# A change to a kernel

A Trainium2 kernel in raw Bass. Each change is traced through the code before it is run; then its result is given, and at the end why.

## The inputs

From the reference program:

~~~python
kernel_name = 'mk_prb_d2_jaxref_r4_18b752'
~~~

The reference program's inputs, by name, type and shape:

~~~text
L0_attn_x: float32 [8, 512, 256]
L0_attn_W_DKV: float32 [256, 64]
L0_attn_W_UK: float32 [64, 256]
L0_attn_W_UV: float32 [64, 256]
L0_attn_W_UQ: float32 [256, 256]
L0_attn_W_O: float32 [256, 256]
L0_ffn_w1_w: float32 [1024, 256]
L0_ffn_w1_s: float32 [1024]
L0_ffn_w2_w: float32 [1024, 256]
L0_ffn_w2_s: float32 [1024]
L0_ffn_h1_w: float32 [1024, 1024]
L0_ffn_h1_s: float32 [1024]
L0_ffn_h2_w: float32 [1024, 1024]
L0_ffn_h2_s: float32 [1024]
L0_ffn_w3_w: float32 [256, 1024]
L0_ffn_w3_s: float32 [256]
L1_attn_Wqkv: float32 [768, 256]
L1_attn_Wout: float32 [256, 256]
L1_attn_Wpos: float32 [16, 4]
L1_attn_coeffs: float32 [4, 101]
L1_ffn_controller: float32 [256, 16, 4]
L1_ffn_f1: float32 [256, 16, 4, 64]
L1_ffn_f2: float32 [16, 4, 64, 256]
L1_ffn_bias: float32 [16, 4, 64]
~~~

## The kernel

This version passes the check below. Parts that the changes do not touch are left out, as marked.

~~~python
from contextlib import ExitStack
import numpy as np
import concourse.bass as bass
from concourse import mybir
F32 = mybir.dt.float32
F32R = mybir.dt.float32r
BF16 = mybir.dt.bfloat16
ALU = mybir.AluOpType
ACT = mybir.ActivationFunctionType
AX_X = mybir.AxisListType.X
P = 128
B, T, D = 8, 512, 256
KD = D // P
TT = T // P
H, HD = 16, 16
PAIRS = H // 2
QUADS = H // 4
HROWS = P // 2
LATENT = 64
HID = 1024
KH = HID // P
NE, ES, ESZ = 16, 4, 64
E = NE * ES
GROUPS = B * T // NE
RES, TAPS = 128, 101
NEG = -1.0e30
MIN_N = 256
PARTS = ((0, 1), (1, 0), (0, 0))
EPS = 1.0e-5
UW = 2 * T - P
class Tally:
    def __init__(self, sem, per=0, grant=0, unit=1):
        self.sem, self.per, self.grant, self.unit = sem, per * unit, grant * unit, unit
    def at(self, k, i=0):
        return i * self.per + (self.grant + k * self.unit)
def consts():
# ... lines 37 to 49 left out
    fir = np.where(n >= 0, ramp[np.clip(n, 0, RES - 1)], 0.0).astype(np.float32)
# ... lines 51 to 54 left out
    half = np.zeros((P, 2, 2, P), np.float32)
    for part in range(2):
        at = part * HROWS + row
        half[np.arange(P), part, 0, at] = 1.0
# ... lines 59 to 77 stand in the diff
        half, half_b = sb("half", [P, 2, 2, P]), sb("half_b", [P, 2, 2, P], BF16)
        c_low = cols[:, 3:4]
        names = ("q", "k", "v", "c")
        raw = {n: sb(f"raw_{n}", [P, KD, D]) for n in names}
# ... lines 82 to 87 left out
        xh, xl = sb("xh", [P, KD, T], F32R), sb("xl", [P, KD, T], F32R)
# ... lines 89 to 100 left out
        out_sb = sb("out_sb", [P, TT, D])
# ... lines 102 to 126 left out
        out_saved = sem("out_saved", 1, grant=1, unit=16)
# ... lines 128 to 198 left out
        def prob_of(n):
            g, j, pr = n // 8, n // 2 % 4, n % 2
            wide = max(T - j * P, MIN_N)
# ... lines 202 to 204 left out
        with nc.Block() as block:
            @block.sync
            def _(sp):
                def emit(kind, b, n, i):
# ... lines 209 to 216 left out
                    if kind == "stack":
# ... lines 218 to 221 left out
                        for pr in range(2):
                            src = parts[64 * (n % 2) + 32 * pr:64 * (n % 2) + 32 * pr + 32, n // 2].bitcast(F32)
                            for s, (first, step) in enumerate(((1, 1), (0, 2), (1, 2))):
                                sp.dma_start(stacks[s:P:4, :, 2 * n + pr].bitcast(F32),
                                             src[:, first:first + step + 1:step]).then_inc(stack_in[n].sem, 16)
# ... lines 227 to 233 left out
                sp.dma_start(x_in[:], x_d[0].rearrange("(t p) d -> p t d", p=P)).then_inc(x_loaded.sem, 16)
# ... lines 235 to 239 left out
                for dst, src in ((cols, c["c_cols"]), (half, c["c_half"])):
                    sp.dma_start(dst[:], src).then_inc(masks_in.sem, 16)
                for dst, src in w["place"]("v", raw["v"], dict(w["loads"])["v"]):
                    sp.dma_start(dst, src).then_inc(w_in["v"].sem, 16)
                sp.dma_start(raw_wo[:], w["wo"].rearrange("(k p) n -> p k n", p=P)).then_inc(w_in["o"].sem, 16)
                sp.wait_ge(blank.sem, 3)
# ... lines 246 to 251 stand in the diff
                    if kind == "ln_rstd":
                        wait(pool, eps_done, 1, b)
                        nc.gpsimd.tensor_tensor(rstd[:], var_eps[:], power[:], ALU.pow).then_inc(rstd_ready.sem, 1)
                    if kind == "x_low":
                        wait(pool, xh_ready, 1, b)
                        pool.tensor_tensor(xl[:], x_full[:], xh[:].bitcast(F32), ALU.subtract).then_inc(xl_ready.sem, 1)
# ... lines 258 to 265 left out
                    if kind == "prob":
                        g, j, pr, wide, q0 = prob_of(n)
# ... lines 268 to 276 left out
            def _(act):
# ... lines 278 to 294 left out
                def emit(kind, b, n, i):
# ... lines 296 to 313 left out
                    if kind == "prob":
                        g, j, pr, wide, q0 = prob_of(n)
# ... lines 316 to 318 left out
                        act.activation(prob[:, n // 2 % RING, 2 * pr:2 * pr + 2, j * P:T],
                                       slot(kind, n)[:, :, j * P - q0:wide], ACT.Exp).then_inc(p_exp.sem, 1)
# ... lines 321 to 324 left out
                    if kind == "mix_copy":
                        wait(act, mt_ps, 1, b)
                        wait(act, ml_ready, 1, b - 1)
# ... lines 328 to 341 stand in the diff
                    dve.wait_ge(w_high.sem, 2)
                    for twice in range(2):
                        cut = slice(twice * LATENT, (twice + 1) * LATENT)
                        dve.tensor_tensor(wc[:, 1, :, cut], raw["c"][:, :, 0:LATENT], wc[:, 0, :, cut].bitcast(F32),
                                          ALU.subtract).then_inc(w_ready.sem, 1)
                    dve.wait_ge(w_high.sem, 3)
                    dve.tensor_tensor(wq[:, 1], raw["q"][:], wq[:, 0].bitcast(F32), ALU.subtract).then_inc(w_ready.sem, 1)
# ... lines 349 to 351 left out
                def more_low_weights():
                    dve.wait_ge(w_high.sem, 5)
                    dve.tensor_tensor(wv[:, 1], raw["v"][:, 0], wv[:, 0].bitcast(F32), ALU.subtract).then_inc(w_ready.sem, 1)
# ... lines 355 to 420 left out
            def _(pe):
# ... lines 422 to 435 left out
                def emit(kind, b, n, i):
# ... lines 437 to 518 left out
                    if kind == "heads_turn":
                        out = claim(kind, n, i)
                        wait(pe, o_copied, 2 * n + 2, b)
                        for half in range(2):
                            for t in range(TT):
                                cut = slice(t * P, (t + 1) * P)
# ... lines 525 to 533 left out
                    if kind == "out":
# ... lines 535 to 540 left out
                                          [(mixt[:, q, k, t * P:(t + 1) * P], wo[:, p, k]) for k in range(KD)
                                           for p, q in PARTS])
# ... lines 543 to 556 stand in the diff
        bias = sb("bias", [P, H, UW])
# ... lines 558 to 562 left out
        xh, xl = sb("xh", [P, KD, T], F32R), sb("xl", [P, KD, T], F32R)
# ... lines 564 to 570 left out
        raw = {n: prob[:, 0, m].rearrange("p (k d) -> p k d", k=KD) for m, n in enumerate(names + ("o",))}
# ... lines 572 to 574 left out
        out_sb = sb("out_sb", [P, TT, D])
# ... lines 576 to 599 left out
        out_saved = sem("out_saved", 1, grant=1, unit=16)
# ... lines 601 to 680 left out
        with nc.Block() as block:
            @block.sync
            def _(sp):
                def load_bias(g):
                    for h in range(4 * g, 4 * g + 4):
                        rising = bass.AP(w["ext"].tensor, w["ext"].offset + h * 2 * T, [[1, P], [1, UW]])
# ... lines 687 to 717 left out
                sp.dma_start(x_in[:], x_d[0].rearrange("(t p) d -> p t d", p=P)).then_inc(x_loaded.sem, 16)
                for dst, src in ((power, c["c_pow"]), (ident, c["c_ident"])):
                    sp.dma_start(dst[:], src).then_inc(consts_in.sem, 16)
                for name, ap in w["loads"]:
                    for dst, src in w["place"](name, raw[name], ap):
                        sp.dma_start(dst, src).then_inc(w_in[name].sem, 16)
                sp.dma_start(raw["o"], w["wo"].rearrange("(k p) n -> p k n", p=P)).then_inc(w_in["o"].sem, 16)
# ... lines 725 to 727 left out
                    load_bias(g)
# ... lines 729 to 734 stand in the diff
                    if kind == "ln_rstd":
                        wait(pool, eps_done, 1, b)
                        nc.gpsimd.tensor_tensor(rstd[:], var_eps[:], power[:], ALU.pow).then_inc(rstd_ready.sem, 1)
                    if kind == "prob" and pooled(n):
                        if n % 8 == 0 and opening(b):
                            pool.wait_ge(bias_in[n // 8].sem, 16 * 4)
                        wait(pool, p_copied, added(n)[1], b)
                        add_bias(pool, n, probs(n)).then_inc(p_pooled.sem, 1)
                pool.memset(minus, -1.0).then_inc(blank.sem, 1)
                pool.memset(stacks[:, 1].bitcast(F32), 0.0).then_inc(blank.sem, 1)
                pool.wait_ge(consts_in.sem, 16 * 2)
                turns(pool, emit)
            @block.scalar
            def _(act):
                act.sem_inc(out_saved.sem, 16)
# ... lines 750 to 875 left out
            def _(pe):
# ... lines 877 to 891 left out
                def emit(kind, b, n, i):
# ... lines 893 to 955 left out
                    if kind == "heads_turn":
                        claim(SINGLE, 1, kind, n, i)
                        wait(pe, o_copied, n + 1, b)
                        for t in range(TT):
                            cut = slice(t * P, (t + 1) * P)
# ... lines 961 to 968 left out
                    if kind == "out":
# ... lines 970 to 976 left out
                                           for p, q in PARTS])
# ... lines 978 to 989 stand in the diff
        self.wpos, self.coeffs, self.fir = sb("wpos", list(wpos.shape)), sb("coeffs", list(coeffs.shape)), fir
        self.cw, self.ext = sb("cw", [TAPS, H]), ext
        self.loaded, self.saved = sem("t_loaded", unit=16).sem, sem("t_saved", unit=16).sem
# ... lines 993 to 1013 stand in the diff
class Layers:
    NAMES = ("w1", "w2", "h1", "h2", "w3")
    def __init__(self, nc, ctx, tag, low_too):
        self.low_too, self.tallies = low_too, []
        def sem(name, per=0, grant=0, unit=1):
            self.tallies.append(Tally(ctx.enter_context(nc.semaphore(f"{tag}_{name}")), per, grant, unit))
            return self.tallies[-1]
        self.sem = sem
        self.xt_in, self.x_in_s = sem("xt_in", 2, unit=16), sem("x_in_s", 2, unit=16)
        self.gu_ps, self.t_done, self.gate_done = sem("gu_ps", KH), sem("t_done", KH), sem("gate_done", KH)
# ... lines 1024 to 1026 left out
        self.out_saved = sem("out_saved", 1, grant=1, unit=16)
        self.half_gated = sem("half_gated", KH)
        if low_too:
            self.lo_in = [sem("lo_in0", 2 * KH + 1, unit=16), sem("lo_in1", 2 * KH, unit=16)]
            self.lo_used = sem("lo_used", 4 * KH + 1, grant=1)
    def pool_batch(self, pool, i, t):
        for n in range(3 * KH):
            layer, o = n // KH, n % KH
# ... lines 1035 to 1040 left out
    def act_batch(self, act, i, t, beside):
# ... lines 1042 to 1053 left out
        for n in range(KH, 3 * KH):
            layer, o = n // KH, n % KH
# ... lines 1056 to 1060 left out
    def dve_batch(self, dve, i, t, beside):
        for n in range(3 * KH):
            layer, o = n // KH, n % KH
# ... lines 1064 to 1072 left out
            else:
                dve.wait_ge(self.h_full.sem, self.h_full.at(n - KH + 1, i))
                dve.tensor_copy(t.hh[layer % 2][:, o], t.full[:, n % 2]).then_inc(self.h_hi.sem, 1)
            beside(n)
        dve.wait_ge(self.out_saved.sem, self.out_saved.at(0, i))
        for m in range(2):
            dve.wait_ge(self.o_ps.sem, self.o_ps.at(m + 1, i))
            dst = t.out_sb[:, 2 * m:2 * m + 2]
            dve.tensor_tensor(dst, t.outs[m][:].rearrange("p (t d) -> p t d", t=2),
                              t.out_s[:].unsqueeze(1).to_broadcast([P, 2, D]), ALU.mult).then_inc(self.scaled.sem, 1)
# ... lines 1083 to 1089 stand in the diff
                    ins = pe.matmul(out, *ps[k], start=first and k == 0, stop=last and k == len(ps) - 1,
                                    skip_group_check=True)
            return ins
        pe.wait_ge(self.xt_in.sem, self.xt_in.at(2, i))
        for o in range(KH):
            cut = slice(o * P, (o + 1) * P)
# ... lines 1096 to 1100 left out
            products(two, [[(t.hi[m][:, k, cut], t.xl[:, k]) for k in range(KD)] for m in ("w1", "w2")], True, False)
            if self.low_too:
                for s in range(2):
                    pe.wait_ge(self.lo_in[s].sem, self.lo_in[s].at(o + 1, i))
                products(two, [[(t.low[:, s, k], t.xh[:, k]) for k in range(KD)] for s in range(2)],
# ... lines 1106 to 1111 stand in the diff
            for k in ks:
                if o == 0:
                    pe.wait_ge(done.sem, done.at(layer * KH + k + 1, i))
                ins = pe.matmul(t.hidden[n % 4][:], t.hi[m][:, k, cut], src[layer % 2][:, k], start=first and k == 0,
                                stop=last and k == KH - 1, skip_group_check=True)
# ... lines 1117 to 1128 left out
        for layer in range(2):
# ... lines 1130 to 1146 left out
        def out_part(b, ks, src, done):
            cut = slice(b * P, (b + 1) * P)
# ... lines 1149 to 1155 left out
        def out_low_part(b):
            if self.low_too:
                cut = slice(b * P, (b + 1) * P)
                pe.wait_ge(self.lo_in[0].sem, self.lo_in[0].at(2 * KH + 1, i))
                last = products([t.outs[b // 2][:, (b % 2) * D:(b % 2 + 1) * D]],
                                [[(t.hh[0][:, k, cut], t.low_w3[:, k]) for k in range(KH)]], False, False)
                if b == TT - 1:
                    last.then_inc(self.lo_used.sem, 1)
# ... lines 1164 to 1173 left out
            out_low_part(b)
            out_part(b, range(KH), t.hl[0], self.h_lo).then_inc(self.o_ps.sem, 1)
# ... lines 1176 to 1233 stand in the diff
            if m in ("w1", "w2"):
                return ap.rearrange("(k p) n -> p k n", p=P)[:, :, bass.ds(i * P, P)], KD * P, KD
            if m == "w3":
                return ap[bass.ds(i * P, P)], D, 1
            return ap[bass.ds(i * P, P), half * HALF:(half + 1) * HALF], HALF, 1
# ... lines 1239 to 1254 stand in the diff
                        if u >= 2:
                            sp.wait_ge(compared.sem, compared.at(2 * (u - 1), i))
                        dst = raw[:, u % 2, 0:wide_]
                        if parts > 1:
                            dst = dst.rearrange("p (k n) -> p k n", k=parts)
                        sp.dma_start(dst, src).then_inc(piece_in[u % 2].sem, 16)
# ... lines 1261 to 1279 stand in the diff
            @block.gpsimd
            def _(pool):
                with pool.Fori(0, B) as i:
# ... lines 1283 to 1304 stand in the diff
                    for u in ((0, 1), (2,), (3,), (4,), (5,), (6,), (), ())[n - 2 * KH]:
                        act.wait_ge(piece_in[u % 2].sem, piece_in[u % 2].at(u // 2 + 1, i))
# ... lines 1307 to 1322 stand in the diff
                dve.memset(worst[:], 0.0).then_inc(worst_done.sem, 1)
                dve.wait_ge(s_in.sem, 16 * 6)
                dve.tensor_scalar(t.gate_s[:], t.gate_s[:], 0.5, None, ALU.mult).then_inc(s_done.sem, 1)
                dve.wait_ge(s_done.sem, 1)
                dve.tensor_tensor(t.both_s[:], t.gate_s[:], t.both_s[:], ALU.mult).then_inc(s_done.sem, 1)
                dve.wait_ge(s_done.sem, 2)
# ... lines 1329 to 1351 left out
                dve.tensor_reduce(top_of[:], psum[0][0:1, 0:P], AX_X, ALU.max).then_inc(found.sem, 1)
                dve.wait_ge(found.sem, 2)
                dve.tensor_scalar(flag[:], top_of[:], 0.0, None, ALU.is_gt).then_inc(found.sem, 1)
# ... lines 1355 to 1363 stand in the diff
        lo_made, raw_in, saved = g.sem("lo_made"), [g.sem(f"raw_in{j}", unit=16) for j in range(2)], \
            [g.sem(f"lo_saved{j}", unit=16) for j in range(2)]
        chunks = [(m, k) for m in names for k in range(deep[m])]
        STREAM = [(m, o) for o in range(KH) for m in ("w1", "w2")] + [("h1", o) for o in range(KH)] + \
                 [("h2", o) for o in range(KH)] + [("w3", 0)]
        lo_raw, lo = (t.x_in, t.attn), (t.tanh, t.gated)
# ... lines 1370 to 1375 left out
        with nc.Block() as block:
            @block.sync
            def _(sp):
                with sp.If(sp.value_load(flag[0:1, 0:1], min_val=0, max_val=1) == 1):
                    for n, (m, k) in enumerate(chunks):
                        if n >= 2:
                            sp.wait_ge(lo_made.sem, n - 1)
                        sp.dma_start(slot(lo_raw, n, m), w[m + "_w"][k * P:(k + 1) * P]).then_inc(raw_in[n % 2].sem, 16)
# ... lines 1384 to 1392 left out
                            sp.wait_ge(g.lo_used.sem, g.lo_used.at(n if m == "w3" else max(n - 1, 0), i))
# ... lines 1394 to 1403 left out
            def _(pool):
                with pool.If(pool.value_load(flag[0:1, 0:1], min_val=0, max_val=1) == 1):
                    with pool.Fori(0, B) as i:
                        g.pool_batch(pool, i, t)
            @block.scalar
            def _(act):
                with act.If(act.value_load(flag[0:1, 0:1], min_val=0, max_val=1) == 1):
                    for n, (m, k) in enumerate(chunks):
                        act.wait_ge(lo_made.sem, n + 1)
                        act.dma_start(lo_d[m][k * P:(k + 1) * P], slot(lo, n, m)).then_inc(saved[n % 2].sem, 16)
                    with act.Fori(0, B) as i:
                        g.act_batch(act, i, t, nothing)
            @block.vector
            def _(dve):
                with dve.If(dve.value_load(flag[0:1, 0:1], min_val=0, max_val=1) == 1):
                    dve.sem_inc(g.lo_used.sem, 1)
                    dve.sem_inc(g.out_saved.sem, 16)
                    for n, (m, k) in enumerate(chunks):
                        dve.wait_ge(raw_in[n % 2].sem, 16 * (n // 2 + 1))
                        if n >= 2:
                            dve.wait_ge(saved[n % 2].sem, 16 * (n // 2))
                        dve.tensor_tensor(slot(lo, n, m), slot(lo_raw, n, m), t.hi[m][:, k].bitcast(F32), ALU.subtract)\
                           .then_inc(lo_made.sem, 1)
                    with dve.Fori(0, B) as i:
                        g.dve_batch(dve, i, t, nothing)
            @block.tensor
            def _(pe):
# ... lines 1431 to 1437 stand in the diff
    front(0, 0)
    for t in range(TT):
        middle(0, 0, t)
    for s in range(2):
        front(s + 1, (s + 1) % 2)
        back(s, s, after(s + 1, (s + 1) % 2))
    with eng.Fori(1, B // 2 - 1) as i:
        for s in range(2):
            front(i * 2 + (s + 1), (s + 1) % 2)
            back(i * 2 + s, s, after(i * 2 + (s + 1), (s + 1) % 2))
# ... lines 1448 to 1454 stand in the diff
        tallies = []
        def sem(name, per=0, grant=0, unit=1):
            tallies.append(Tally(ctx.enter_context(nc.semaphore(f"s_{name}")), per, grant, unit))
            return tallies[-1]
        G = P // NE
        ident, tie, parity, group = sb("ident", [P, P]), sb("tie", [P, T]), sb("parity", [P, T]), sb("group", [P, G])
        w_raw, w_low = sb("w_raw", [P, KD, E]), sb("w_low", [P, KD, P], F32R)
        w_high = sb("w_high", [P, KD, P], F32R)
        xh, xl = sb("xh", [P, 2, KD, T], F32R), sb("xl", [P, 2, KD, T], F32R)
# ... lines 1464 to 1471 left out
        xt_in = [sem(f"xt_in{s}", 2, unit=16) for s in range(2)]
# ... lines 1473 to 1491 left out
        def slot_wait(eng, tally, k, b, s):
            if isinstance(b, int):
                if tally.at(k, b // 2) > 0:
                    eng.wait_ge(tally.sem, tally.at(k, b // 2))
            else:
                eng.wait_ge(tally.sem, b * (tally.per // 2) + (tally.at(k) - s * (tally.per // 2)))
        def chosen(n, b):
# ... lines 1499 to 1502 left out
        with nc.Block() as block:
            @block.sync
            def _(sp):
                def front(b, s):
                    if isinstance(b, int) and b == 1:
                        first.load(sp)
                    wait(sp, lg_ps, -1, b)
                    sp.dma_start(xh[:, s].bitcast(F32), xh_d[b]).then_inc(xt_in[s].sem, 16)
                    sp.dma_start(xl[:, s].bitcast(F32), xl_d[b]).then_inc(xt_in[s].sem, 16)
# ... lines 1512 to 1517 stand in the diff
                    slot_wait(pool, xn_in[s], 1, b, s)
                    wait(pool, th_ready, 1, b)
                    wait(pool, sel_ps, 2 * TT, b - 2)
                    pool.tensor_tensor(tl[:, s], xn[:, s], th[:, s].bitcast(F32), ALU.subtract).then_inc(tl_ready.sem, 1)
                def back(b, s, after):
                    wait(pool, perm_ready, 1, b)
                    if not isinstance(b, int) or b >= 2:
# ... lines 1525 to 1527 left out
                    pool.dma_start(pt_d[b], picks[:, s]).then_inc(pt_saved[s].sem, 16)
# ... lines 1529 to 1533 left out
            def _(act):
                act.dma_start(w_raw[:], controller.rearrange("(k p) n -> p k n", p=P)).then_inc(w_in.sem, 16)
                for dst, src in ((tie, "c_tie"), (group, "c_group"), (ident, "c_ident"), (parity, "c_parity")):
                    act.dma_start(dst[:], c[src]).then_inc(consts_in.sem, 16)
                def front(b, s):
                    slot_wait(act, xn_in[s], 1, b, s)
                    wait(act, sel_ps, 2 * TT, b - 2)
                    act.activation(th[:, s], xn[:, s], ACT.Copy).then_inc(th_ready.sem, 1)
                def back(b, s, after):
                    for n in range(2 * TT):
                        if n not in BY_DVE:
                            wait(act, sel_ps, n + 1, b)
                            act.activation(chosen(n, b), picked(n), ACT.Copy)\
                               .then_inc(copied["act"].sem, 1)
                skewed(act, front, nothing, back)
            @block.vector
            def _(dve):
# ... lines 1551 to 1557 left out
                def front(b, s):
# ... lines 1559 to 1621 left out
class Turns:
    R, TURNS = 2, E // 4
    def __init__(self, nc, ctx, f1, f2, bias):
        def sb(name, shape):
            return ctx.enter_context(nc.sbuf_tensor(f"e_{name}", shape, F32))
        def sem(name, per=0, unit=1):
            return Tally(ctx.enter_context(nc.semaphore(f"e_{name}")), per, 0, unit)
        self.f1, self.f2, self.bias = f1, f2, bias
        self.bias_raw, self.bias_sb = sb("bias_raw", [P, E]), sb("bias", [P, E // 2])
        self.w1, self.w2 = [sb("w1_0", [P, KD, self.R * P])], [sb("w2_0", [P, self.R, D])]
        self.bias_in, self.bias_ready = sem("bias_in", unit=16), sem("bias_ready")
        self.w1_in, self.w2_in = ([sem(f"{n}_in{s}", 1, unit=16) for s in range(2)] for n in ("w1", "w2"))
    def more(self, nc, ctx):
        for n, tiles, shape in (("w1", self.w1, [P, KD, self.R * P]), ("w2", self.w2, [P, self.R, D])):
            tiles.append(ctx.enter_context(nc.sbuf_tensor(f"e_{n}_1", shape, F32)))
# ... lines 1637 to 1644 left out
    def load(self, sp):
        for a in range(2):
            sp.dma_start(self.bias_raw[a * ESZ:(a + 1) * ESZ, :], self.bias).then_inc(self.bias_in.sem, 16)
        self.load_w1(sp, 0)
        self.load_w2(sp, 0)
# ... lines 1650 to 1655 left out
def apply(nc, sel, first, pt_d, x_d, attn_d, out_d, c):
    with ExitStack() as ctx:
        def sb(name, shape, dt=F32):
            return ctx.enter_context(nc.sbuf_tensor(f"e_{name}", shape, dt))
        def sem(name, per=0, unit=1):
            return Tally(ctx.enter_context(nc.semaphore(f"e_{name}")), per, 0, unit)
# ... lines 1662 to 1664 left out
        w1, w2 = first.w1, first.w2
        inner, ident = sb("inner", [P, 2, GROUPS]), sb("ident", [P, P])
        rows, picks = sb("rows", [P, 2, C, D]), sb("picks", [P, 2, T])
        x_in, attn, out_sb = sb("x_in", [P, 2, TT, D]), sb("attn", [P, 2, TT, D]), sb("out_sb", [P, 2, TT, D])
# ... lines 1669 to 1675 left out
        saved = [sem(f"saved{s}", 1, unit=16) for s in range(2)]
# ... lines 1677 to 1693 left out
        with nc.Block() as block:
            @block.sync
            def _(sp):
                def load_sums(b):
                    s = b % 2
                    sp.dma_start(picks[:, s], pt_d[b]).then_inc(picks_in[s].sem, 16)
                    for dst, src in ((x_in, x_d), (attn, attn_d)):
                        sp.dma_start(dst[:, s], src[b].rearrange("(t p) d -> p t d", p=P)).then_inc(sums_in[s].sem, 16)
                sp.dma_start(ident[:], c["c_ident"]).then_inc(ident_in.sem, 16)
# ... lines 1703 to 1717 left out
            def _(pool):
                for b in range(B):
                    wait(pool, sums_in[b % 2], 32 * (b // 2 + 1))
                    pool.tensor_tensor(x_in[:, b % 2], x_in[:, b % 2], attn[:, b % 2], ALU.add).then_inc(added.sem, 1)
            @block.scalar
            def _(act):
                def hidden(v):
                    wait(act, in_ps, v + 1)
                    wait(act, out_ps, v - 1)
                    act.activation(inner[:, v % 2], in_banks[v % 2][:, 0:GROUPS], ACT.Relu,
                                   bias=first.bias_sb[:, v:v + 1]).then_inc(inner_ready.sem, 1)
                def output(v):
                    wait(act, out_ps, v + 1)
                    act.activation(place(0, v), out_bank(0, v), ACT.Copy).then_inc(placed[0].sem, 1)
                act.wait_ge(first.bias_ready.sem, 2)
                late(hidden, output)
                for u in range(TILES):
                    wait(act, turned[0], u + 1)
                    wait(act, sum_ps, u - 1)
                    act.activation(rows[:, u % 2, 0:C // 2], turned_rows(0, u), ACT.Copy).then_inc(rows_ready[0].sem, 1)
# ... lines 1738 to 1760 left out
            def _(pe):
# ... lines 1762 to 1772 left out
                def output(v):
# ... lines 1774 to 1779 left out
                    for k in range(KD):
                        for a in range(2):
                            half = slice(a * ESZ, (a + 1) * ESZ)
# ... lines 1783 to 1788 left out
                def turn(u):
                    for half in range(2):
# ... lines 1791 to 1799 left out
                        ins.then_inc(turned[half].sem, 1)
                def total(u):
# ... lines 1802 to 1804 left out
                    for half in range(2):
                        wait(pe, rows_ready[half], u + 1)
# ... lines 1807 to 1814 left out
                for u in range(TILES):
                    if u + 1 < TILES:
# ... lines 1817 to 1833 stand in the diff
        "L1_attn_Wpos", "L1_attn_coeffs", "L1_ffn_controller", "L1_ffn_f1", "L1_ffn_f2", "L1_ffn_bias"]
# ... lines 1835 to 1838 left out
def program(nc, a, out, c):
    def scratch(name, shape, dt=F32):
        return nc.dram_tensor(name, shape, dt, kind=SCRATCH).ap()
    xh_d, xl_d = scratch("xh", [B, P, KD, T]), scratch("xl", [B, P, KD, T])
    attn_d = scratch("attn", [B, T, D])
# ... lines 1844 to 1850 left out
    x1_d, ext_d = scratch("x1", [B, T, D]), scratch("ext", [H, 2 * T])
    lo_d = {m: scratch(f"lo_{m}", list(a[f"L0_ffn_{m}_w"].shape)) for m in ("w1", "w2", "h1", "h2", "w3")}
# ... lines 1853 to 1859 left out
    w1 = {"loads": [(name, wqkv[:, n * D:(n + 1) * D]) for n, name in enumerate("qkv")],
          "wo": a["L1_attn_Wout"], "place": place1, "ext": ext_d}
    attention(nc, "l1", 1, x1_d, attn1_d, yh_d, yl_d, yn_d, w1, c)
    pt_d, inter_d = scratch("pt", [B, P, T]), scratch("inter", [GROUPS, E, D])
    with nc.sbuf_tensor("sel", [P, KD, E, GROUPS], F32) as sel:
# ... lines 1865 to 1888 left out
~~~

## The check

Each version is built for the chip and then run in the instruction-level simulator with its race detector on. The run must end, and the outputs must be finite and agree with the reference within bounds. A version can fail by a data race, a semaphore race, a deadlock, NaN or inf, wrong values, a read of memory that it has not written, or a refusal by the build. The simulator fills memory that was never written with NaN and refuses most reads of bytes that still belong to an earlier tile.

## Change 1, to the kernel above

~~~diff
--- before.py
+++ after.py
@@ -59,19 +59,20 @@
         half[:, part, 1] = np.where(np.arange(P)[None, :] > at[:, None], NEG, 0.0)
     return {"c_half": half, "c_parity": odd, "c_flip": np.ascontiguousarray(np.eye(P, dtype=np.float32)[::-1]), "c_ident": np.eye(P, dtype=np.float32), "c_cols": cols, "c_mask": mask, "c_fir": fir,
             "c_tie": tie, "c_group": group, "c_pow": np.full((P, TT), -0.5, np.float32)}
-def clear(nc, tallies):
-    with nc.Block() as block:
-        @block.sync
-        def _(sp):
-            for tally in tallies:
-                sp.sem_clear(tally.sem)
-def latent_attention(nc, x_d, out_d, xh_d, xl_d, w, c):
+def clears(sp, tallies):
+    numbers = sorted(tally.sem.num for tally in tallies)
+    first = 0
+    for n in range(1, len(numbers) + 1):
+        if n == len(numbers) or numbers[n] != numbers[n - 1] + 1:
+            sp.sem_clear(range(numbers[first], numbers[n - 1] + 1))
+            first = n
+def latent_attention(nc, x_d, out_d, xh_d, xl_d, w, c, sems, front):
     with ExitStack() as ctx:
         def sb(name, shape, dt=F32):
             return ctx.enter_context(nc.sbuf_tensor(f"l0_{name}", shape, dt))
         tallies = []
         def sem(name, per=0, grant=0, unit=1):
-            tallies.append(Tally(ctx.enter_context(nc.semaphore(f"l0_{name}")), per, grant, unit))
+            tallies.append(Tally(sems.enter_context(nc.semaphore(f"l0_{name}")), per, grant, unit))
             return tallies[-1]
         STEPS, LAG, RING = 32, 13, 4
         ident, cols, power = sb("ident", [P, P]), sb("cols", [P, 4]), sb("power", [P, TT])
@@ -246,6 +247,7 @@
                 sp.dma_start(stacks[HROWS - 1:P:HROWS, 1].bitcast(F32), minus).then_inc(keyed.sem, 16)
                 turns(sp, emit)
                 sp.wait_ge(x_saved.sem, x_saved.at(2, B - 1))
+                front.load(sp)
             @block.gpsimd
             def _(pool):
                 def emit(kind, b, n, i):
@@ -328,14 +330,17 @@
                         act.copy(mix_full[:], slot("mix_turn", 0)[:]).then_inc(mt_full.sem, 1)
                     if kind == "out":
                         wait(act, out_saved, 1, b - 1)
+                        if isinstance(b, int) and b == B - 1:
+                            front.round(act)
                         wait(act, out_ps, 1, b)
                         act.copy(out_sb[:].rearrange("p (a t) d -> p a (t d)", a=2), slot(kind, 0)[:])\
                            .then_inc(out_ready.sem, 1)
                     if kind == "store":
                         wait(act, out_ready, 1, b)
-                        act.dma_start(out_d[b].rearrange("(t p) d -> p t d", p=P), out_sb[:]).then_inc(out_saved.sem, 16)
+                        last = isinstance(b, int) and b == B - 1
+                        act.dma_start(out_d[b].rearrange("(t p) d -> p t d", p=P), out_sb[:])\
+                           .then_inc(front.attn_saved.sem if last else out_saved.sem, 16)
                 turns(act, emit)
-                act.wait_ge(out_saved.sem, out_saved.at(1, B - 1))
             @block.vector
             def _(dve):
                 def low_weights():
@@ -543,14 +548,14 @@
                         ins.then_inc(out_ps.sem, 1)
                 pe.wait_ge(consts_in.sem, 16 * 2)
                 turns(pe, emit)
-        clear(nc, tallies)
-def biased_attention(nc, x_d, out_d, xh_d, xl_d, xn_d, w, c):
+    return tallies
+def biased_attention(nc, x_d, out_d, xh_d, xl_d, xn_d, w, c, sems, used):
     with ExitStack() as ctx:
         def sb(name, shape, dt=F32):
             return ctx.enter_context(nc.sbuf_tensor(f"l1_{name}", shape, dt))
         tallies = []
         def sem(name, per=0, grant=0, unit=1):
-            tallies.append(Tally(ctx.enter_context(nc.semaphore(f"l1_{name}")), per, grant, unit))
+            tallies.append(Tally(sems.enter_context(nc.semaphore(f"l1_{name}")), per, grant, unit))
             return tallies[-1]
         STEPS, LAG, RING, TAKEN = 32, 12, 4, 3
         ident, power = sb("ident", [P, P]), sb("power", [P, TT])
@@ -729,6 +734,7 @@
                 turns(sp, emit)
                 sp.wait_ge(x_saved.sem, x_saved.at(2, B - 1))
                 sp.wait_ge(xn_saved.sem, xn_saved.at(1, B - 1))
+                clears(sp, used)
             @block.gpsimd
             def _(pool):
                 def emit(kind, b, n, i):
@@ -978,12 +984,7 @@
                         ins.then_inc(out_ps.sem, 1)
                 pe.wait_ge(consts_in.sem, 16 * 2)
                 turns(pe, emit)
-        clear(nc, tallies)
-def attention(nc, tag, layer, x_d, out_d, xh_d, xl_d, xn_d, w, c):
-    if layer == 0:
-        latent_attention(nc, x_d, out_d, xh_d, xl_d, w, c)
-    else:
-        biased_attention(nc, x_d, out_d, xh_d, xl_d, xn_d, w, c)
+    return tallies
 class BiasTable:
     def __init__(self, nc, sb, sem, wpos, coeffs, ext_d, c, banks, fir, ext):
         self.sources, self.ext_d, self.banks = (wpos, coeffs, c["c_fir"]), ext_d, banks
@@ -993,21 +994,25 @@
         self.cw_ps, self.cw_ready, self.ext_ps, self.ext_ready = \
             (sem(f"t_{n}").sem for n in ("cw_ps", "cw_ready", "ext_ps", "ext_ready"))
     def load(self, eng):
-        for dst, src in zip((self.wpos, self.coeffs, self.fir), self.sources):
+        for dst, src in zip((self.wpos, self.coeffs), self.sources):
             eng.dma_start(dst[:], src).then_inc(self.loaded, 16)
+    def load_fir(self, eng):
+        eng.dma_start(self.fir, self.sources[2]).then_inc(self.loaded, 16)
     def store(self, eng):
         eng.wait_ge(self.ext_ready, 2)
-        eng.dma_start(self.ext_d, self.ext[:]).then_inc(self.saved, 16)
-    def products(self, pe):
+        eng.dma_start(self.ext_d, self.ext).then_inc(self.saved, 16)
+    def first_product(self, pe):
         pe.wait_ge(self.loaded, 16 * 3)
         pe.matmul(self.banks[0][0:TAPS, 0:H], self.coeffs[:], self.wpos[:], start=True, stop=True).then_inc(self.cw_ps, 1)
+    def products(self, pe):
         pe.wait_ge(self.cw_ready, 1)
         for n in range(2):
             pe.matmul(self.banks[1 + n][0:H, :], self.cw[:], self.fir[:, n * T:(n + 1) * T], start=True, stop=True)\
               .then_inc(self.ext_ps, 1)
-    def copies(self, act):
+    def first_copy(self, act):
         act.wait_ge(self.cw_ps, 1)
         act.activation(self.cw[:], self.banks[0][0:TAPS, 0:H], ACT.Copy).then_inc(self.cw_ready, 1)
+    def copies(self, act):
         for n in range(2):
             act.wait_ge(self.ext_ps, n + 1)
             act.activation(self.ext[:, n * T:(n + 1) * T], self.banks[1 + n][0:H, :], ACT.Copy).then_inc(self.ext_ready, 1)
@@ -1083,7 +1088,7 @@
             dve.wait_ge(self.added.sem, self.added.at(1, i))
             dve.wait_ge(self.scaled.sem, self.scaled.at(m + 1, i))
             dve.tensor_tensor(dst, t.x_in[:, 2 * m:2 * m + 2], dst, ALU.add).then_inc(self.out_done.sem, 1)
-    def pe_batch(self, pe, i, t, parts_there):
+    def pe_batch(self, pe, i, t, parts_there, beside=None):
         def products(outs_, pairs, first, last):
             for k in range(len(pairs[0])):
                 for out, ps in zip(outs_, pairs):
@@ -1106,6 +1111,8 @@
                          False, False).then_inc(self.lo_used.sem, 2)
             products(two, [[(t.hi[m][:, k, cut], t.xh[:, k]) for k in range(KD)] for m in ("w1", "w2")],
                      False, True).then_inc(self.gu_ps.sem, 1)
+            if beside:
+                beside(o)
         def part(n, ks, src, done, first, last):
             layer, o = n // KH, n % KH
             m, cut = ("h1", "h2")[layer], slice(o * P, (o + 1) * P)
@@ -1176,58 +1183,91 @@
 class Tiles:
     pass
 FULL_PASS = ExitStack()
-def ffn(nc, x_d, attn_d, xh_d, xl_d, out_d, w, c, lo_d, bias):
+class Front:
+    CH, HALF = 1024, HID // 2
+    WIDE = {"w1": HID, "w2": HID, "h1": HID, "h2": HID, "w3": D}
+    DEEP = {"w1": KD, "w2": KD, "h1": KH, "h2": KH, "w3": KH}
+    BLOCKS = [(m, half) for half in range(2) for m in ("w1", "w2")] + [(m, k) for m in ("h1", "h2") for k in range(KH)] + \
+             [("w3", half) for half in range(2)]
+    EARLY = 4
+    def __init__(self, nc, ctx, sems, x_d, attn_d, xh_d, xl_d, out_d, w, c, lo_d, bias):
+        def sb(name, shape, dt=F32):
+            return ctx.enter_context(nc.sbuf_tensor(f"f_{name}", shape, dt))
+        self.w, self.ident_d, self.xh_d, self.xl_d = w, c["c_ident"], xh_d, xl_d
+        t = self.t = Tiles()
+        t.xh, t.xl = sb("xh", [P, KD, T], F32R), sb("xl", [P, KD, T], F32R)
+        self.raw = sb("raw", [P, 2, self.CH])
+        t.hi = {m: sb(f"hi_{m}", [P, KD, HID], F32R) for m in ("w1", "w2")}
+        t.gate_s, t.both_s, t.h1_s, t.h2_s = (sb(n, [P, KH]) for n in ("gate_s", "both_s", "h1_s", "h2_s"))
+        t.out_s, self.ident = sb("out_s", [P, D]), sb("ident", [P, P])
+        f = self.f = Layers(nc, sems, "f", False)
+        self.s_in, self.made, self.attn_saved = f.sem("s_in", unit=16), f.sem("made"), f.sem("attn_saved", unit=16)
+        self.block_in = [f.sem(f"block_in{j}", unit=16) for j in range(2)]
+    def cut_of(self, n, whole):
+        m, k = self.BLOCKS[n]
+        if m in ("w1", "w2"):
+            return whole[:, :, k * self.HALF:(k + 1) * self.HALF]
+        return whole[:, k * KH // 2:(k + 1) * KH // 2] if m == "w3" else whole[:, k]
+    def block_raw(self, n):
+        deep = {"w1": KD, "w2": KD, "w3": KH // 2}.get(self.BLOCKS[n][0], 1)
+        return self.raw[:, n % 2] if deep == 1 else self.raw[:, n % 2].rearrange("p (k n) -> p k n", k=deep)
+    def load_x(self, sp, b):
+        sp.dma_start(self.t.xh[:].bitcast(F32), self.xh_d[b]).then_inc(self.f.xt_in.sem, 16)
+        sp.dma_start(self.t.xl[:].bitcast(F32), self.xl_d[b]).then_inc(self.f.xt_in.sem, 16)
+    def load_block(self, sp, n):
+        if n >= 2:
+            sp.wait_ge(self.made.sem, n - 1)
+        source = self.w[self.BLOCKS[n][0] + "_w"].rearrange("(k p) n -> p k n", p=P)
+        sp.dma_start(self.block_raw(n), self.cut_of(n, source)).then_inc(self.block_in[n % 2].sem, 16)
+    def make(self, act, n):
+        act.wait_ge(self.block_in[n % 2].sem, 16 * (n // 2 + 1))
+        act.activation(self.cut_of(n, self.t.hi[self.BLOCKS[n][0]]), self.block_raw(n), ACT.Copy).then_inc(self.made.sem, 1)
+    def load(self, sp):
+        t, w = self.t, self.w
+        self.load_x(sp, 0)
+        for n in range(2):
+            self.load_block(sp, n)
+        for dst, src in ((self.ident, self.ident_d), (t.gate_s, w["w1_s"]), (t.both_s, w["w2_s"]), (t.h1_s, w["h1_s"]),
+                         (t.h2_s, w["h2_s"])):
+            sp.dma_start(dst[:], src).then_inc(self.s_in.sem, 16)
+        s3 = w["w3_s"]
+        sp.dma_start(t.out_s[:], bass.AP(s3.tensor, s3.offset, [[0, P], [1, D]])).then_inc(self.s_in.sem, 16)
+        for n in range(2, self.EARLY + 2):
+            self.load_block(sp, n)
+    def round(self, act):
+        for n in range(self.EARLY):
+            self.make(act, n)
+def layers(nc, x_d, attn_d, xh_d, xl_d, out_d, w, c, lo_d, bias, front, used):
     with ExitStack() as ctx:
         def sb(name, shape, dt=F32):
             return ctx.enter_context(nc.sbuf_tensor(f"f_{name}", shape, dt))
-        names = Layers.NAMES
-        wide = {"w1": HID, "w2": HID, "h1": HID, "h2": HID, "w3": D}
-        deep = {"w1": KD, "w2": KD, "h1": KH, "h2": KH, "w3": KH}
-        t = Tiles()
-        t.hi = {m: sb(f"hi_{m}", [P, deep[m], wide[m]], F32R) for m in names}
-        t.gate_s, t.both_s, t.h1_s, t.h2_s = (sb(n, [P, KH]) for n in ("gate_s", "both_s", "h1_s", "h2_s"))
-        t.out_s = sb("out_s", [P, D])
+        names, wide, deep, HALF, BLOCKS = Layers.NAMES, front.WIDE, front.DEEP, front.HALF, front.BLOCKS
+        t, f, raw, ident = front.t, front.f, front.raw, front.ident
+        for m in ("h1", "h2", "w3"):
+            t.hi[m] = sb(f"hi_{m}", [P, deep[m], wide[m]], F32R)
         t.low = sb("low", [P, 2, KH, P], F32R)
         t.low_w3 = t.low[:].rearrange("p s k n -> p (s k n)").rearrange("p (k n) -> p k n", k=KH)
         psum = [ctx.enter_context(nc.psum_tensor(f"f_ps{j}", [P, T], F32)) for j in range(8)]
         t.gates, t.ups, t.hidden, t.outs = psum[0:2], psum[2:4], psum[4:6] + psum[2:4], psum[6:8]
-        t.xh, t.xl = sb("xh", [P, KD, T], F32R), sb("xl", [P, KD, T], F32R)
         t.x_in, t.attn, t.out_sb = sb("x_in", [P, TT, D]), sb("attn", [P, TT, D]), sb("out_sb", [P, TT, D])
         t.tanh, t.gated, t.full = (sb(n, [P, 2, T]) for n in ("tanh", "gated", "full"))
         t.hh = [sb(f"hh{j}", [P, KH, T], F32R) for j in range(2)]
         t.hl = [sb(f"hl{j}", [P, KH, T], F32R) for j in range(2)]
-        ident, flag = sb("ident", [P, P]), sb("flag", [1, 1], mybir.dt.int32)
-        CH, HALF = 1024, HID // 2
-        raw = sb("raw", [P, 2, CH])
+        flag = sb("flag", [1, 1], mybir.dt.int32)
         rounded, junk = sb("rounded", [P, HALF], F32R), sb("junk", [P, HALF])
-        BLOCKS = [(m, half) for half in range(2) for m in ("w1", "w2")] + [(m, k) for m in ("h1", "h2") for k in range(KH)] + \
-                 [("w3", half) for half in range(2)]
         PIECES = (("w1", 0), ("w2", 0), ("w3", 0), ("h1", 0), ("h1", 1), ("h2", 0), ("h2", 1))
         peaks, worst = sb("peaks", [P, 2, len(PIECES)]), sb("worst", [P, 2, len(PIECES)])
         worst_of, top_of = sb("worst_of", [P, 1]), sb("top_of", [1, 1])
-        f = Layers(nc, ctx, "f", False)
-        s_in, s_done, made = f.sem("s_in", unit=16), f.sem("s_done"), f.sem("made")
-        block_in = [f.sem(f"block_in{j}", unit=16) for j in range(2)]
+        s_in, made = front.s_in, front.made
+        s_done = f.sem("s_done")
         piece_in = [f.sem(f"piece_in{j}", per, unit=16) for j, per in enumerate((4, 3))]
         p_rounded, compared = f.sem("p_rounded", len(PIECES)), f.sem("compared", 2 * len(PIECES))
         worst_done, found, worst_ps, held = f.sem("worst_done", 1, grant=1), f.sem("found"), f.sem("worst_ps"), f.sem("held")
-        table = BiasTable(nc, sb, f.sem, *bias, c, psum[1:4],
-                          t.tanh[0:TAPS].rearrange("p k n -> p (k n)"), t.gated[0:H].rearrange("p k n -> p (k n)"))
+        table = BiasTable(nc, sb, f.sem, *bias, c, [psum[4], psum[4], psum[5]],
+                          t.out_sb[0:TAPS].rearrange("p k n -> p (k n)"), t.attn[0:H].rearrange("p k n -> p (k n)"))
         needs = {("gate", 0): 2, ("gate", 1): 4, ("h1", 0): 4 + KH, ("h2", 0): 4 + 2 * KH, ("w3", 0): len(BLOCKS)}
         def parts_there(pe, what, half):
             pe.wait_ge(made.sem, needs[what, half])
-        def block_of(n):
-            m, k = BLOCKS[n]
-            ap = w[m + "_w"]
-            if m in ("w1", "w2"):
-                cut = slice(k * HALF, (k + 1) * HALF)
-                return ap.rearrange("(k p) n -> p k n", p=P)[:, :, cut], t.hi[m][:, :, cut], KD
-            if m == "w3":
-                cut = slice(k * KH // 2, (k + 1) * KH // 2)
-                return ap.rearrange("(k p) n -> p k n", p=P)[:, cut], t.hi[m][:, cut], KH // 2
-            return ap[k * P:(k + 1) * P], t.hi[m][:, k], 1
-        def block_raw(n):
-            return raw[:, n % 2] if block_of(n)[2] == 1 else raw[:, n % 2].rearrange("p (k n) -> p k n", k=block_of(n)[2])
         def piece_of(u, i):
             m, half = PIECES[u]
             ap = w[m + "_w"]
@@ -1239,16 +1279,11 @@
         with nc.Block() as block:
             @block.sync
             def _(sp):
-                def load(b):
-                    sp.dma_start(t.xh[:].bitcast(F32), xh_d[b]).then_inc(f.xt_in.sem, 16)
-                    sp.dma_start(t.xl[:].bitcast(F32), xl_d[b]).then_inc(f.xt_in.sem, 16)
-                def load_sums(b):
+                clears(sp, used)
+                def load_x(b):
                     sp.dma_start(t.x_in[:], x_d[b].rearrange("(t p) d -> p t d", p=P)).then_inc(f.x_in_s.sem, 16)
+                def load_attn(b):
                     sp.dma_start(t.attn[:], attn_d[b].rearrange("(t p) d -> p t d", p=P)).then_inc(f.x_in_s.sem, 16)
-                def load_block(n):
-                    if n >= 2:
-                        sp.wait_ge(made.sem, n - 1)
-                    sp.dma_start(block_raw(n), block_of(n)[0]).then_inc(block_in[n % 2].sem, 16)
                 def pieces(i):
                     for u in range(len(PIECES)):
                         src, wide_, parts = piece_of(u, i)
@@ -1261,19 +1296,30 @@
                 def store(b):
                     sp.wait_ge(f.out_done.sem, f.out_done.at(2, b))
                     sp.dma_start(out_d[b].rearrange("(t p) d -> p t d", p=P), t.out_sb[:]).then_inc(f.out_saved.sem, 16)
-                load(0)
-                for n in range(4):
-                    load_block(n)
-                load_sums(0)
-                for n in range(4, len(BLOCKS)):
-                    load_block(n)
+                load_x(0)
+                sp.wait_ge(front.attn_saved.sem, 16)
+                load_attn(0)
+                for n in range(front.EARLY + 2, len(BLOCKS)):
+                    front.load_block(sp, n)
                 sp.wait_ge(made.sem, len(BLOCKS))
-                with sp.Fori(0, B - 1) as i:
+                with sp.Fori(0, B - 2) as i:
                     sp.wait_ge(f.gu_ps.sem, f.gu_ps.at(KH, i))
-                    load(i + 1)
+                    front.load_x(sp, i + 1)
                     pieces(i)
                     store(i)
-                    load_sums(i + 1)
+                    load_x(i + 1)
+                    load_attn(i + 1)
+                sp.wait_ge(f.gu_ps.sem, f.gu_ps.at(KH, B - 2))
+                front.load_x(sp, B - 1)
+                table.load(sp)
+                pieces(B - 2)
+                store(B - 2)
+                load_x(B - 1)
+                sp.wait_ge(f.out_saved.sem, f.out_saved.at(1, B - 2))
+                table.load_fir(sp)
+                table.store(sp)
+                sp.wait_ge(table.saved, 16)
+                load_attn(B - 1)
                 pieces(B - 1)
                 store(B - 1)
                 sp.wait_ge(f.out_saved.sem, f.out_saved.at(1, B - 1))
@@ -1283,22 +1329,14 @@
                     f.pool_batch(pool, i, t)
             @block.scalar
             def _(act):
-                act.dma_start(ident[:], c["c_ident"]).then_inc(s_in.sem, 16)
-                for dst, src in ((t.gate_s, "w1_s"), (t.both_s, "w2_s"), (t.h1_s, "h1_s"), (t.h2_s, "h2_s")):
-                    act.dma_start(dst[:], w[src]).then_inc(s_in.sem, 16)
-                s3 = w["w3_s"]
-                act.dma_start(t.out_s[:], bass.AP(s3.tensor, s3.offset, [[0, P], [1, D]])).then_inc(s_in.sem, 16)
-                def make(n):
-                    act.wait_ge(block_in[n % 2].sem, 16 * (n // 2 + 1))
-                    act.activation(block_of(n)[1], block_raw(n), ACT.Copy).then_inc(made.sem, 1)
                 def make_beside(n):
                     if n < KH:
-                        make(4 + n)
+                        front.make(act, 4 + n)
                     elif n < 2 * KH:
-                        make(4 + n)
+                        front.make(act, 4 + n)
                         if n == 2 * KH - 1:
-                            make(5 + n)
-                            make(6 + n)
+                            front.make(act, 5 + n)
+                            front.make(act, 6 + n)
                     else:
                         round_piece(0, n)
                 def round_piece(i, n):
@@ -1307,16 +1345,18 @@
                         act.wait_ge(compared.sem, compared.at(2 * u, i))
                         wide_ = piece_of(u, 0)[1]
                         act.activation(rounded[:, 0:wide_], raw[:, u % 2, 0:wide_], ACT.Copy).then_inc(p_rounded.sem, 1)
-                for n in range(4):
-                    make(n)
+                def table_beside(n):
+                    if n == 4:
+                        table.first_copy(act)
+                    if n == KH - 2:
+                        table.copies(act)
+                    if n >= 2 * KH:
+                        round_piece(B - 1, n)
                 act.wait_ge(s_done.sem, 2)
                 f.act_batch(act, 0, t, make_beside)
-                with act.Fori(1, B) as i:
+                with act.Fori(1, B - 1) as i:
                     f.act_batch(act, i, t, lambda n: round_piece(i, n) if n >= 2 * KH else None)
-                table.load(act)
-                table.copies(act)
-                table.store(act)
-                act.wait_ge(table.saved, 16)
+                f.act_batch(act, B - 1, t, table_beside)
             @block.vector
             def _(dve):
                 dve.sem_inc(f.out_saved.sem, 16)
@@ -1355,9 +1395,16 @@
                 dve.wait_ge(found.sem, 3)
             @block.tensor
             def _(pe):
-                with pe.Fori(0, B) as i:
+                with pe.Fori(0, B - 1) as i:
                     f.pe_batch(pe, i, t, parts_there)
-                table.products(pe)
+                def table_beside(o):
+                    if o == 3:
+                        table.first_product(pe)
+                    if o == 5:
+                        table.products(pe)
+                    if o == KH - 1:
+                        pe.wait_ge(table.ext_ready, 2)
+                f.pe_batch(pe, B - 1, t, parts_there, table_beside)
                 pe.wait_ge(found.sem, 1)
                 pe.transpose(psum[0][0:1, 0:P], worst_of[:], ident[:]).then_inc(worst_ps.sem, 1)
         g = Layers(nc, FULL_PASS, "g", True)
@@ -1431,7 +1478,7 @@
                 with pe.If(pe.value_load(flag[0:1, 0:1], min_val=0, max_val=1) == 1):
                     with pe.Fori(0, B) as i:
                         g.pe_batch(pe, i, t, all_there)
-        clear(nc, f.tallies)
+    return f.tallies
 def skewed(eng, front, middle, back):
     def after(b, s):
         return lambda t: middle(b, s, t)
@@ -1448,7 +1495,7 @@
     front(B - 1, 1)
     back(B - 2, 0, after(B - 1, 1))
     back(B - 1, 1, lambda t: None)
-def choose(nc, sel, xh_d, xl_d, xn_d, pt_d, controller, c, first):
+def choose(nc, sel, xh_d, xl_d, xn_d, pt_d, controller, c, first, used):
     with ExitStack() as ctx:
         def sb(name, shape, dt=F32):
             return ctx.enter_context(nc.sbuf_tensor(f"s_{name}", shape, dt))
@@ -1512,6 +1559,7 @@
                     wait(sp, tl_ready, -1, b)
                     sp.dma_start(xn[:, s], xn_d[b]).then_inc(xn_in[s].sem, 16)
                 skewed(sp, front, nothing, nothing)
+                clears(sp, used)
             @block.gpsimd
             def _(pool):
                 def front(b, s):
@@ -1817,17 +1865,29 @@
                         turn(u + 1)
                     total(u)
 LATER = []
+def attention(nc, tag, layer, x_d, out_d, xh_d, xl_d, xn_d, w, c):
+    LATER.append((x_d, out_d, xh_d, xl_d, w, c) if layer == 0 else (x_d, out_d, xh_d, xl_d, xn_d, w, c))
+def ffn(nc, x_d, attn_d, xh_d, xl_d, out_d, w, c, lo_d, bias):
+    LATER.append((x_d, attn_d, xh_d, xl_d, out_d, w, c, lo_d, bias))
 def select(nc, sel, xh_d, xl_d, xn_d, pt_d, controller, c):
     LATER.append((xh_d, xl_d, xn_d, pt_d, controller, c))
 def experts(nc, sel, inter_d, f1, f2, bias, c):
     LATER.append((f1, f2, bias))
 def combine(nc, inter_d, pt_d, x_d, attn_d, out_d):
-    chosen, weights = LATER
+    first_layer, forward, second_layer, chosen, weights = LATER
+    late = ExitStack()
+    with ExitStack() as f_sems:
+        with ExitStack() as f_tiles, ExitStack() as sems:
+            front = Front(nc, f_tiles, f_sems, *forward)
+            used = latent_attention(nc, *first_layer, sems, front)
+            tallies = layers(nc, *forward, front, used)
+        used = biased_attention(nc, *second_layer, late, tallies)
     with ExitStack() as ctx:
         sel = ctx.enter_context(nc.sbuf_tensor("chosen", [P, KD, E, GROUPS], F32))
         first = Turns(nc, ctx, *weights)
-        choose(nc, sel, *chosen, first)
+        choose(nc, sel, *chosen, first, used)
         apply(nc, sel, first, pt_d, x_d, attn_d, out_d, chosen[-1])
+    late.close()
 _INS = ["L0_attn_x", "L0_attn_W_DKV", "L0_attn_W_UK", "L0_attn_W_UV", "L0_attn_W_UQ", "L0_attn_W_O",
         "L0_ffn_w1_w", "L0_ffn_w1_s", "L0_ffn_w2_w", "L0_ffn_w2_s", "L0_ffn_h1_w", "L0_ffn_h1_s",
         "L0_ffn_h2_w", "L0_ffn_h2_s", "L0_ffn_w3_w", "L0_ffn_w3_s", "L1_attn_Wqkv", "L1_attn_Wout",
~~~

### Trace

1. Hunks in order.
 - `clear` becomes `clears`, which issues ranged `sem_clear` calls. `latent_attention` takes `sems` and `front`.
 - l0 sync gains `front.load(sp)`.
 - l0 scalar gains `front.round(act)`, its last store increments `attn_saved`, and the final `out_saved` wait goes.
 - l0 and l1 return their tallies, and l1 sync clears the f tallies.
 - `BiasTable` is split into `load_fir`, `first_product` and `first_copy`.
 - `pe_batch` gets `beside`.
 - `Front` owns `xh`, `xl`, `raw`, `hi_w1`, `hi_w2`, the scales and `ident`.
 - `layers` moves the bias table into batch B-1, on psum[4], psum[5], `out_sb` and `attn`.
 - `choose` clears l1. `combine` runs everything.

2. `LATER` must hold five tuples. `attention`, `ffn`, `attention`, `select`, `experts` append five in program order. The layer 0 tuple has six items (x_d, out_d, xh_d, xl_d, w, c) and `latent_attention` takes those plus `sems, front`. Layer 1 has seven plus `late, tallies`. `Front(nc, f_tiles, f_sems, *forward)` takes nine, in order. Arities agree.

3. Weight blocks. There are 4 + 16 + 2 = 22 BLOCKS. In l0, `load_block(0)` and `(1)` do not wait; blocks 2 to 5 wait for `made` 1, 2, 3, 4. `round` makes blocks 0 to 3, so `made` reaches 4 and blocks 4 and 5 sit in `raw[:, 0]` and `raw[:, 1]`. In `layers`, sync starts at block 6 waiting `made` ≥ 5. Scalar makes 4+n for n = 0..15 (blocks 4 to 19), then at n = 15 `5 + n` = 20 and `6 + n` = 21. Block 21 loads after `made` ≥ 20, met by block 19. `make(4)` waits `block_in[0]` ≥ 48, which blocks 0, 2 and 4 supply. The count closes. `t.hi["h1"]` is set in `layers` before the first `make(4)` is built, and `load_block` touches only the source.

4. Can l0 deadlock? Scalar stops in "out" of batch B-1 on `block_in[0]` until sync ends its turns and passes `x_saved`. Sync's printed work is the loads, the stacks and the wait on `x_saved`, which precede the final product. The body of `turns` is left out, so whether b is an int there is not printed; `skewed` in this file peels its last batches as ints. No printed line makes sync wait on the last "out".

5. Scales. `Front.load` issues ident plus four scales plus `out_s`: six increments of `s_in`. `dve.wait_ge(s_in.sem, 16 * 6)` matches, and scalar waits `s_done` 2 before `act_batch`.

6. The removed wait. The last l0 store reads `l0_out_sb` and only `sp.wait_ge(front.attn_saved.sem, 16)` awaits it. For DRAM this is enough, since `load_attn(0)` follows. But SBUF: `l0_out_sb` is released when `latent_attention` ends, and the store may still be reading. Which writes in `layers` precede the wait? `load_x(0)` into `x_in`; scalar's makes of blocks 4 and 5, into the first 8 KiB of `h1`; the first `tanh`, `gated`, `full`, `hh[0]` and `hl[0]` columns. `make(6)` needs block 6, loaded after the wait, so later scalar work is ordered. Overlap depends on addresses. From the common base, `h1`, `h2`, `w3`, `low` take 32 + 32 + 8 + 8 = 80 KiB, so `x_in` lies at 80 to 84 KiB and `tanh` at 92 KiB. The offset of `l0_out_sb` follows lines 82 to 100, which are left out. This remains open: a possible data race, not shown.

7. Clears. The l0 numbers are cleared by sync at the start of the `layers` block. Is any l0 increment still in flight? The last store was redirected to `attn_saved`; the earlier stores are awaited by `wait(act, out_saved, 1, b - 1)`. The l0 numbers stay reserved until `sems` closes after `layers`, so l1 takes them cleared. The f numbers are cleared in l1 and freed after it; the l1 numbers live in `late` until after `apply`. A range covers only numbers in its sorted list, since `clears` breaks at every gap. No clear meets a live wait.

8. `layers` sync, last trips. `Fori(0, B - 2)` covers i = 0..5, prefetching up to batch 6; the tail handles 6 and 7. `x_in_s` still gets two increments per batch. `load_x(i+1)` follows `store(i)`, which waits `out_done.at(2, i)`, so vector has read `x_in`, and pool's add came before it by `added`.

9. The table's memory. `fir` is `out_sb[0:101]`, 1024 floats. `load_fir` follows `out_saved.at(1, 6)` = 6·16 + 16 + 16 = 128, so store 6 has landed. Who writes `out_sb` next? Vector in batch 7 after `o_ps`, which PE issues after `wait_ge(table.ext_ready, 2)` at o = 7. Closed. `ext` is `attn[0:16]`; scalar writes it after `ext_ps`, after `loaded` ≥ 48, after `out_done` of batch 6. `load_attn(7)` waits `saved` 16. Closed.

10. The table's banks. psum[4] and psum[5] are `hidden[0:2]`. `loaded` ≥ 48 orders the first product behind batch 6's outputs, hence behind all hidden reads. The cw result is read before `cw_ready`, then psum[4] is overwritten with start=True. The skill's PSUM page makes two engines on one bank × quadrant an error; here the semaphores separate them, and hidden part 0 follows `ext_ready` 2.

11. Cycle check in batch 7. PE at o = 3 waits for `fir`, which needs batch 6 finished; that uses only earlier instructions of scalar, vector, pool and PE. Scalar at n = 4 waits `cw_ps`, issued after o = 3. PE at o = 5 waits `cw_ready`. Scalar at n = 6 needs gates of o = 6 and `ext_ps` from o = 5; PE at o = 6 needs only older gate banks. PE at o = 7 waits `ext_ready`, given by n = 6. No cycle. Pool's attn wait comes only after sync stores ext, which needs n = 6; pool's work for n < 8 does not print a need for `attn`.

12. Space. The f tensors are the same set as before, split in two. l0 gains about 8 + 8 + 16 + 1.6 KiB; its total cannot be formed from the printed lines.

13. Weighing. Every counted chain closes: blocks, scales, table, clears. The riskiest new access is `load_x(0)` into SBUF that may still belong to the last l0 store; its ordering against `attn_saved` comes one line too late, and only placement keeps them apart. The table's riskiest reuse is closed by `pe.wait_ge(table.ext_ready, 2)`. The forecast is a pass, with a data race in step 6 as the chief alternative.

Verdict before the run: it passes the check (chance of passing: 62 in 100).

### Result

The version passed the check.

## Why change 1 passed

A near version failed with a data race:

~~~text
PsumBankConflict: PSUM bank conflict (core 0): Activation READ(f_ps4) and the earlier PE WRITE(f_ps4) both use PSUM bank 4, partitions 0-31, and nothing orders them: the earlier instruction is PE instruction #6041 and engine Activation is only synchronized with PE instructions through #6035.
Prior Instruction I-5074 :  PE Matmult wait:S[f_h_hi]>=174 out=[dt.float32@f_ps4_set:[[512, 128], [1, 512]]] in=[dt.float32r@f_hh0_set+2560:[[4096, 128], [1, 512]], dt.float32r@f_hi_h1_set+5120:[[8192, 128], [1, 128]]] start_tensor_calc=False stop_tensor_calc=False tile_size=(128, 128) tile_position=(0, 0) 
[cut]
~~~

From that version to this one:

~~~diff
--- before.py
+++ after.py
@@ -1347,7 +1347,7 @@
                         act.activation(rounded[:, 0:wide_], raw[:, u % 2, 0:wide_], ACT.Copy).then_inc(p_rounded.sem, 1)
                 def table_beside(n):
-                    if n == 5:
+                    if n == 4:
                         table.first_copy(act)
-                    if n == KH - 1:
+                    if n == KH - 2:
                         table.copies(act)
                     if n >= 2 * KH:
@@ -1399,8 +1399,10 @@
                     f.pe_batch(pe, i, t, parts_there)
                 def table_beside(o):
-                    if o == 4:
+                    if o == 3:
                         table.first_product(pe)
-                    if o == KH - 2:
+                    if o == 5:
                         table.products(pe)
+                    if o == KH - 1:
+                        pe.wait_ge(table.ext_ready, 2)
                 f.pe_batch(pe, B - 1, t, parts_there, table_beside)
                 pe.wait_ge(found.sem, 1)
~~~

It holds. The place most easily broken is PSUM bank 4, which the table and the last batch's hidden products share. `table.products` writes `self.banks[1 + n]`, so psum[4] and psum[5], and `t.hidden` begins with the same two.

Scalar's `copies` must read them before PE's `part` for h1 writes them. The line that keeps this is PE's `pe.wait_ge(table.ext_ready, 2)` at `o == KH - 1`. It stands after the last gate and up products and before any hidden product.

The near version had no such wait. It issued the table products at `o == KH - 2` and copied at `n == KH - 1`. PE could run on into the hidden products. The message names a PE write to `f_ps4` from `f_hh0_set+2560` and `f_hi_h1_set+5120`. With 512 columns per hh step and 1024 per weight step both offsets are k = 5, and weight cut 0 is hidden product 0. The Activation read is likely the first `copies` read; the message does not show it.

The rule comes from the message: nothing ordered the two on one bank. The PSUM page states the same for engines sharing a bank and quadrant.

Moving the copies to `n == KH - 2` with the products at `o == 5` puts them earlier. Either move without the wait is not run.

The trace in hindsight. The forecast was right. Step 10 decided it: it put the table on the hidden banks and closed them with "hidden part 0 follows `ext_ready` 2", which is the line the near version lacked. Step 11 added that the wait makes no cycle.

Step 6's list of early writes is short: it leaves out vector's `dve.memset(worst[:], 0.0)`, which waits for nothing either. Recounted: 22 blocks; `out_saved` 128, a grant of 16 plus seven stores; `block_in[0]` 48.

Steps 4, 11 and 12 rested partly on left-out lines: the body of `turns`, the bodies of `act_batch` and `pool_batch`, and the l0 space total. Step 6 left the last l0 store against early writes open, with the placement unprinted. The pass settles that no race was found there in the simulator and that the build fits; it shows nothing about the chip.

To carry over. When side work on one engine borrows PSUM banks that the same batch's later matmuls write, check that the matmul engine waits for the reader's last copy before its first write to each borrowed bank.
